# A change to a kernel

A Trainium2 kernel in Tile. Each change is traced through the code before it is run; then its result is given, and at the end why.

## The inputs

From the reference program:

~~~python
kernel_name = 'mk_seq_preln_d2_jaxref_r4_9f7fee'
~~~

The reference program's inputs, by name, type and shape:

~~~text
L0_attn_inputs: float32 [8, 1024, 256]
L0_attn_attn_mask: bool [256, 256]
L0_attn_Wq: float32 [256, 256]
L0_attn_bq: float32 [256]
L0_attn_Wk: float32 [256, 256]
L0_attn_bk: float32 [256]
L0_attn_Wv: float32 [256, 256]
L0_attn_bv: float32 [256]
L0_attn_Wo: float32 [256, 256]
L0_attn_bo: float32 [256]
L0_attn_ln1_g: float32 [256]
L0_attn_ln1_b: float32 [256]
L0_attn_W1: float32 [256, 1024]
L0_attn_b1: float32 [1024]
L0_attn_W2: float32 [1024, 256]
L0_attn_b2: float32 [256]
L0_attn_ln2_g: float32 [256]
L0_attn_ln2_b: float32 [256]
L0_ffn_w1: float32 [256, 1024]
L0_ffn_b1: float32 [1024]
L0_ffn_w2: float32 [1024, 256]
L0_ffn_b2: float32 [256]
L1_attn_W_qkv: float32 [768, 256]
L1_attn_b_qkv: float32 [768]
L1_ffn_w_gate: float32 [704, 256]
L1_ffn_w_up: float32 [704, 256]
L1_ffn_w_down: float32 [256, 704]
~~~

## The kernel

This version passes the check below. Parts that the changes do not touch are left out, as marked.

~~~python
from contextlib import ExitStack
import concourse.bass as bass
import concourse.tile as tile
from concourse import mybir
from concourse._compat import with_exitstack
from concourse.masks import make_block_diagonal, make_identity, make_upper_triangular
F32 = mybir.dt.float32
I32 = mybir.dt.int32
BF16 = mybir.dt.bfloat16
AF = mybir.ActivationFunctionType
ALU = mybir.AluOpType
AX = mybir.AxisListType
P = 128
D = 256
H = 16
DH = D // H
FF = 1024
NF = FF // P
INTER = 704
V_PADS = 5
W_FF = 5
RES = 10
HALVES = 5
LAG = 2
QB = 16
G = 4
GT = G * P
LN_EPS = 1e-5
ATT_EPS = 1e-6
MM_BANKS, TR_BANKS = 6, 2
INTER_TILES = [(t * P, min(P, INTER - t * P)) for t in range((INTER + P - 1) // P)]
class Plan:
    SETS = {AF.Gelu: 1, AF.Exp: 2, AF.Sigmoid: 3, AF.Silu: 4}
    def __init__(self, tc, nc):
        self.tc, self.nc = tc, nc
        self.free = {}
        self.done = {}
        self.by = {}
        self.banks = {}
        self.used = {}
        self.held = set()
        self.last_pe = None
        self.act_set = 0
        self.parts = []
        for name in ("tensor", "vector", "scalar", "gpsimd", "sync"):
            setattr(self, name, Queue(self, name))
    def bank(self, tag, n, tile_):
        name = tile_.tensor.name
        banks = self.banks.setdefault(tag, [])
        if len(banks) == n:
            old = min((b for b in banks if b not in self.held), key=lambda b: self.used[b])
            banks.remove(old)
            self.used[name] = self.used[old]
        else:
            self.used[name] = 0.0
        banks.append(name)
    def bank_free(self, tag, n, count):
        banks = self.banks.get(tag, [])
        if len(banks) + count <= n:
            return 0.0
        times = sorted(self.used[b] for b in banks if b not in self.held)
        k = count - (n - len(banks)) - 1
        return times[k] if k < len(times) else float("inf")
    def took(self, queue, op, args, kw):
        aps = [x for x in list(args) + list(kw.values()) if isinstance(x, bass.AP)]
        outs = [kw["out"] if "out" in kw else aps[0]]
        if kw.get("accum_out") is not None:
            outs.append(kw["accum_out"])
        size = 1
        for ap in aps:
            n = 1
            for d in ap.shape[1:]:
                n *= d
            size = max(size, n)
        after = 0.06
        if queue == "tensor":
            size = 1
            for d in outs[0].shape[1:]:
                size *= d
            cost = size * (0.84e-3 if op == "transpose" else 1.68e-3)
            if op == "matmul" and (kw["lhsT"].shape[-1] <= 32 or kw["lhsT"].shape[0] <= 32):
                cost *= 0.25
            after = 0.2
        elif queue == "vector":
            each = {"reciprocal": 6.2e-3, "tensor_tensor_scan": 2.15e-3}.get(op, 1.05e-3)
            cost = 0.15 + each * size
        elif queue == "scalar":
            cost = 0.2 + 0.95e-3 * size
            for x in args:
                if not isinstance(x, bass.AP) and self.SETS.get(x, self.act_set) != self.act_set:
                    self.act_set = self.SETS[x]
                    cost += 1.3
        elif queue == "gpsimd":
            cost = 0.4 + 1.3e-3 * size
        else:
            cost, after = 0.1, 2.5
        start = self.free.get(queue, 0.0)
        for ap in aps:
            name = ap.tensor.name
            if self.by.get(name) != queue:
                start = max(start, self.done.get(name, 0.0))
            if name not in self.done:
                start = max(start, self.used.get(name, 0.0))
        end = start + cost
        self.free[queue] = end
        for ap in outs:
            self.done[ap.tensor.name] = end + after
            self.by[ap.tensor.name] = queue
        for ap in aps:
            if ap.tensor.name in self.used:
                self.used[ap.tensor.name] = max(self.used[ap.tensor.name], end + after)
    @staticmethod
    def pe(*tiles, mm=0, tr=0, when=None, at=None):
        return "tensor", tiles, mm, tr, when, at
    @staticmethod
    def act(*tiles, when=None, at=None):
        return "scalar", tiles, 0, 0, when, at
    @staticmethod
    def dve(*tiles, when=None, at=None):
        return "vector", tiles, 0, 0, when, at
    def ready(self, need):
        queue, tiles, mm, tr, when, at = need
        if when is not None and not when():
            return None
        t = 0.0
        for x in tiles:
            t = max(t, self.done.get(x.tensor.name, 0.0))
        if mm:
            t = max(t, self.bank_free("mm", MM_BANKS, mm))
        if tr:
            t = max(t, self.bank_free("tr", TR_BANKS, tr))
        return max(t, self.free.get(queue, 0.0) - (0.0 if queue == "tensor" else 0.5))
    def start(self, part, at):
        need = next(part, None)
        if need is not None:
            self.parts.append([part, need, at if need[5] is None else need[5]])
    def run(self):
        while self.parts:
            now = self.free.get("tensor", 0.0)
            best = None
            for part in self.parts:
                t = self.ready(part[1])
                if t is None:
                    continue
                key = (0.0, part[2]) if t <= now else (t - now, part[2])
                if best is None or key < best[0]:
                    best = key, part
            assert best is not None, "every part waits for another"
            if best[0][0] > 0.0:
                self.free["tensor"] = now + best[0][0]
# ... lines 151 to 158 left out
class Queue:
    def __init__(self, plan, name):
        self.plan, self.name = plan, name
        self.engine = getattr(plan.nc, name)
    def __getattr__(self, op):
        method = getattr(self.engine, op)
        def issue(*args, **kw):
            plan = self.plan
            ins = method(*args, **kw)
            if self.name == "tensor":
                if plan.last_pe is not None:
                    plan.tc.add_manual_dep(
                        ins.ins,
                        plan.last_pe,
                        mybir.DependencyInfo(
                            mybir.DependencyClass.NoSync, mybir.DependencyReason.DATA
                        ),
                        reason="order of issue",
                    )
                plan.last_pe = ins.ins.name
            plan.took(self.name, op, args, kw)
            return ins
        return issue
@with_exitstack
def block_stack_kernel(ctx: ExitStack, tc: tile.TileContext, a: dict, out: bass.AP):
    plan = Plan(tc, tc.nc)
    nc, pe, dve, act = plan, plan.pe, plan.dve, plan.act
    x_dram = a["L0_attn_inputs"]
    B, L, _ = x_dram.shape
    NCH = L // P
    NG = NCH // G
    const = ctx.enter_context(tc.tile_pool(name="const", bufs=1))
    big = ctx.enter_context(tc.tile_pool(name="big", bufs=1))
    wk = ctx.enter_context(tc.tile_pool(name="wk", bufs=2))
    sm = ctx.enter_context(tc.tile_pool(name="sm", bufs=4))
    hbm = ctx.enter_context(tc.tile_pool(name="hbm", bufs=1, space=bass.MemoryType.DRAM))
    ps = ctx.enter_context(tc.tile_pool(name="ps", bufs=MM_BANKS, space=bass.MemoryType.PSUM))
    pt = ctx.enter_context(tc.tile_pool(name="pt", bufs=TR_BANKS, space=bass.MemoryType.PSUM))
    def mm_bank():
        bank = ps.tile([P, 512], F32, tag="mm", name="mm")
        plan.bank("mm", MM_BANKS, bank)
        return bank
    def tr_bank():
        bank = pt.tile([P, 4, P], F32, tag="tr", name="tr")
        plan.bank("tr", TR_BANKS, bank)
        return bank
    def temp(tag, name, bufs, width=D):
        t = wk.tile([P, width], F32, tag=tag, name=name, bufs=bufs)
        return t
    def lin(name):
        return temp("lin", name, 6)
    def flow512(name):
        return temp("flow512", name, 9, 512)
    def soft(name):
        return temp("soft", name, 6)
    def soft512(name):
        return temp("soft512", name, 7, 512)
    def kept(shape, name, bufs):
        t = big.tile(shape, F32, tag=name, name=name, bufs=bufs)
        return t
    def small(shape, name, bufs=4):
        t = sm.tile(shape, F32, tag=name, name=name, bufs=bufs)
        return t
    def load_row(name, width):
        t = const.tile([P, width], F32, tag=f"b_{name}", name=f"b_{name}")
        nc.sync.dma_start(out=t, in_=a[name].partition_broadcast(P))
        return t
    def load_tiles(name, width, kt):
        t = const.tile([P, kt, width], F32, tag=f"w_{name}", name=f"w_{name}")
        nc.sync.dma_start(out=t, in_=a[name].rearrange("(k p) n -> p k n", p=P))
        return t
    def load_cols(name, n):
        t = const.tile([P, n], F32, tag=f"c_{name}", name=f"c_{name}")
        nc.sync.dma_start(out=t, in_=a[name])
        return t
    ident = const.tile([P, P], F32, name="ident")
    make_identity(tc.nc, ident)
    triu = const.tile([P, P], F32, name="triu")
    make_upper_triangular(tc.nc, triu)
    bdiag = const.tile([P, P], F32, name="bdiag")
    make_block_diagonal(tc.nc, bdiag, DH)
    parity = const.tile([P, 2], F32, name="parity")
# ... lines 241 to 243 left out
    neghalf = const.tile([P, 1], F32, name="neghalf")
    nc.vector.memset(neghalf, -0.5)
    one = const.tile([P, 1], F32, name="one")
    nc.vector.memset(one, 1.0)
    hsum = const.tile([P, 4, 32], F32, name="hsum")
# ... lines 249 to 253 left out
    pos_i = sm.tile([P, P], I32, tag="e", name="pos_i", bufs=1)
# ... lines 255 to 258 left out
    pos = const.tile([P, P], F32, name="pos")
    nc.vector.tensor_copy(pos, pos_i)
    rpos = const.tile([P, NG, P], F32, name="rpos")
# ... lines 262 to 264 left out
    row_i = const.tile([P, 1], I32, name="row_i")
    nc.gpsimd.iota(row_i, pattern=[[0, 1]], base=0, channel_multiplier=1)
    nc.vector.tensor_scalar(row_i, row_i, 16, None, ALU.bitwise_and)
    src = const.tile([P, 1], F32, name="src")
    nc.vector.tensor_copy(src, row_i)
    nc.vector.tensor_scalar(src, src, 1.0 / 16.0, None, ALU.mult)
    sink = const.tile([P, 1], F32, name="sink")
    nc.vector.tensor_scalar(sink, src, -1.0, 1.0, ALU.mult, ALU.add)
    sign = const.tile([P, 1], F32, name="sign")
    nc.vector.tensor_scalar(sign, src, 2.0, -1.0, ALU.mult, ALU.add)
    upper = const.tile([P, 1], F32, name="upper")
    nc.vector.tensor_scalar(upper, sink, 3e38, 1.0, ALU.mult, ALU.add)
    lower = const.tile([P, 1], F32, name="lower")
    nc.vector.tensor_scalar(lower, upper, -1.0, None, ALU.mult)
    same = const.tile([P, G, 32], F32, name="same")
# ... lines 280 to 282 left out
    front = const.tile([P, G, 32], F32, name="front")
# ... lines 284 to 289 left out
    for i in range(V_PADS):
        v = const.tile([P, H, 32], F32, name=f"v_pad{i}")
        nc.gpsimd.memset(v, 0.0)
        v_pads.append(v)
    def load_x(c):
        x = temp("x", "x", 4)
        s, i = divmod(c, NCH)
        nc.sync.dma_start(out=x, in_=x_dram[s, i * P : (i + 1) * P, :])
        return x
    xs = {c: load_x(c) for c in range(G)}
    wqkv = const.tile([P, 2, 3 * D], F32, name="wqkv")
    bqk1 = const.tile([P, 4], F32, name="bqk1")
# ... lines 302 to 320 left out
    wv3 = const.tile([P, 2, D], F32, name="wv3")
# ... lines 322 to 326 left out
    wqk = const.tile([P, 2, D], F32, name="wqk")
    bqk = const.tile([P, 2], F32, name="bqk")
    wgT = const.tile([P, 2, INTER], F32, name="wgT")
    wuT = const.tile([P, 2, INTER], F32, name="wuT")
    wdT = const.tile([P, len(INTER_TILES), D], F32, name="wdT")
    def ln_stats(src):
        st = small([P, 6], "ln_st")
        nc.vector.bn_stats(st, src)
        mv = small([P, 2], "ln_mv")
        nc.vector.bn_aggr(mv, st)
        ve = small([P, 1], "ln_ve")
        nc.gpsimd.tensor_scalar(ve, mv[:, 1:2], LN_EPS, 1.0, ALU.add, ALU.mult)
        rstd = small([P, 1], "ln_rstd")
        nc.gpsimd.tensor_tensor(rstd, ve, neghalf, ALU.pow)
        return mv[:, 0:1], rstd
    def layernorm(dst, src):
        mean, rstd = ln_stats(src)
        yield dve(rstd)
        nc.vector.tensor_scalar(dst, src, mean, rstd, ALU.subtract, ALU.mult)
    def layernorm_affine(dst, src, gain, shift):
        mean, rstd = ln_stats(src)
        yield dve(rstd)
        nc.vector.scalar_tensor_tensor(src, src, mean, gain, ALU.subtract, ALU.mult)
        nc.vector.scalar_tensor_tensor(dst, src, rstd, shift, ALU.mult, ALU.add)
    def transposed(dst, srcs, copy):
        bank = tr_bank()
        for i, src in enumerate(srcs):
            nc.tensor.transpose(bank[:, i, :], src, ident)
        copy(dst, bank[:, : len(srcs), :])
    def halves(t):
        return [t[:, 0:P], t[:, P : 2 * P]]
    def two(t):
        return t.rearrange("p (k t) -> p k t", k=2)
    def blocks(t, width):
        return t[:, :width].rearrange("p (b e) -> p b e", e=QB)
    def wide(v, rows, nb):
        return v.unsqueeze(2).to_broadcast([rows, nb, QB])
    def fp4(src, width, rows=P):
        nb = width // QB
        src = src[:rows, :width]
        amax = small([P, INTER // QB], "x_amax", 2)[:rows, :nb]
        nc.vector.tensor_reduce(
            amax, blocks(src, width), AX.X, ALU.max, apply_absolute_value=True
        )
        sc = small([P, INTER // QB], "x_s", 3)[:rows, :nb]
        nc.vector.tensor_scalar(sc, amax, 1.0 / 6.0, 1e-12, ALU.mult, ALU.max)
        rc = small([P, INTER // QB], "x_r", 2)[:rows, :nb]
        nc.vector.reciprocal(rc, sc)
        yield dve(rc)
        nc.vector.scalar_tensor_tensor(
            blocks(src, width),
            blocks(src, width),
            1.0 - 2.0**-23,
            wide(rc, rows, nb),
            ALU.mult,
            ALU.mult,
        )
        c = wk.tile([P, INTER], BF16, tag="q_c", name="q_c", bufs=2)[:rows, :width]
        nc.scalar.activation(c, src, AF.Square, scale=(2.0**22 / 6.0) ** 0.5)
        yield dve(c)
        nc.vector.tensor_scalar(c, c, 2.0**22 * 4.0 / 3.0, None, ALU.add)
        nc.vector.tensor_tensor(src, src, c, ALU.add)
        yield dve(src)
        nc.vector.tensor_tensor(src, src, c, ALU.subtract)
        nc.vector.tensor_tensor(
            blocks(src, width), blocks(src, width), wide(sc, rows, nb), ALU.mult
        )
    def fp4_weights():
# ... lines 395 to 409 left out
        for i, (src, turns) in enumerate(pieces):
            for j in range(i, min(i + 3, len(pieces))):
                if j not in raws:
                    ahead = pieces[j][0]
                    raws[j] = soft("w_raw")[: ahead.shape[0], : ahead.shape[1]]
                    nc.sync.dma_start(out=raws[j], in_=ahead)
            rows, width = src.shape
            raw = raws.pop(i)
# ... lines 418 to 424 left out
            for k, (dst, c0, n) in enumerate(turns):
                nc.scalar.copy(dst, bank[:n, k, :rows])
        weights.add("fp4")
    def softmax_weights():
        turned = []
        raws = []
        for i in range(2):
            raw = two(soft512("wqk_raw"))
            raws.append(raw)
            nc.sync.dma_start(
                out=raw,
                in_=a["L1_attn_W_qkv"][:, i * D : (i + 1) * D].rearrange("(k p) n -> p k n", p=P),
            )
        for raw in raws:
            t = two(soft512("wqk_T"))
            for f in range(2):
                yield pe(raw, tr=1, at=1.5)
                transposed(
                    t[:, f, :].rearrange("p (k t) -> p k t", k=2),
# ... lines 444 to 470 left out
    def v_columns(v, pairs):
        return bass.AP(
            tensor=v.tensor,
            offset=v.offset + 64 * pairs.start,
            ap=[list(v.ap[0]), [64, len(pairs)], [64 - DH, 2], [1, DH]],
        )
    weights = set()
    def head_sums(prods):
        bank = mm_bank()[:, :P]
# ... lines 480 to 490 left out
    def spread(packed, tiles):
        flat = hbm.tile([32, GT], F32, tag="packed", name="packed", bufs=4)
        nc.sync.dma_start(out=flat.rearrange("r (t l) -> t r l", l=P), in_=packed)
        out = {}
        for b in tiles:
            t = out[b] = flow512("spread")
            nc.sync.dma_start(
                out=t,
                in_=bass.AP(
                    tensor=flat.tensor,
                    offset=flat.offset + 8 * b * GT,
                    ap=[[GT, 8], [0, DH], [1, GT]],
                ),
            )
        return out
    def running(out, cur, carry, b, first, last):
        nc.vector.tensor_tensor_scan(
            out,
            one.to_broadcast([P, GT]),
            cur,
            ATT_EPS if first else carry[:, b : b + 1],
            ALU.mult,
            ALU.add,
        )
        if not last:
            nc.vector.tensor_copy(carry[:, b : b + 1], out[:, GT - 1 :])
    flows = B * NG
    seqs = [{"past": {"chunks": 0}, "n2T": {}, "vt": {}, "normed": 0} for _ in range(B)]
    groups = [{"res": {}, "hT": {}, "nT": {}, "turned": {}} for _ in range(flows)]
# ... lines 520 to 532 left out
    }
    def half_of(p, kind, half):
        halves_ = groups[p][kind]
        if half not in halves_:
            halves_[half] = two(kept([P, GT], "half", HALVES))
            count["halves"] += 1
        return halves_[half]
    def half_fits(p, kind, half):
        return half in groups[p][kind] or count["halves"] < HALVES
    def turn_half(p, kind, i, src):
        dst = half_of(p, kind, i // 2)
        j = i % 2
        transposed(dst[:, :, j * P : (j + 1) * P], halves(src), nc.scalar.copy)
        turned = groups[p]["turned"]
        turned[kind, i // 2] = turned.get((kind, i // 2), 0) + 1
    def linear_group(p):
        s, g = divmod(p, NG)
        past = seqs[s]["past"]
        first, last = g == 0, g == NG - 1
# ... lines 552 to 554 left out
        n0T = None
        def front(i):
# ... lines 557 to 562 left out
            yield from layernorm(n0, x)
            nc.gpsimd.tensor_tensor(rc, n0, bo, ALU.add)
            if c + G < B * NCH:
                xs[c + G] = load_x(c + G)
            yield pe(n0, tr=1)
            transposed(n0T[:, :, i * P : (i + 1) * P], halves(n0), nc.scalar.copy)
            fronts.append(i)
        fronts = []
        yield dve(at=p, when=lambda: count["v"] == p * G)
        n0T = two(kept([P, 2 * GT], "n0T", 1))
        for i in range(G):
            plan.start(front(i), p + 0.03 * i)
        yield pe(at=p + 0.1, when=lambda: len(fronts) == G and count["linear"] == p * G)
        qk = [kept([P, 2, GT], name, 1) for name in ("q", "k")]
        cur = [qk[b // 2][:, b % 2, :] for b in range(4)]
        for b in (2, 0, 3, 1):
# ... lines 579 to 588 left out
            nc.scalar.activation(cur[b], bank, AF.Sigmoid, bias=bqk1[:, b : b + 1])
# ... lines 590 to 600 left out
        bank = head_sums(prods)
# ... lines 602 to 604 left out
        flow = small([P, P], "flow", 1)
        nc.vector.scalar_tensor_tensor(flow, pos, float(g * GT), r1, ALU.add, ALU.mult)
        weighted = spread(flow, (2, 0, 3, 1))
        for n, b in enumerate((2, 0, 3, 1)):
            other = (b + 2) % 4
            w = weighted[b]
# ... lines 611 to 620 left out
        bank = head_sums(prods)
# ... lines 622 to 626 left out
        nc.scalar.activation(e, e, AF.Exp, scale=sign, accum_out=total)
        yield pe(total, mm=1)
        bank = mm_bank()[:, 0:1]
        nc.tensor.matmul(
# ... lines 631 to 638 left out
        ahead = small([P, 1], "ahead", 2)
        nc.scalar.copy(ahead, bank)
        yield dve(ahead)
        div = small([P, P], "div", 1)
# ... lines 643 to 649 left out
        scale = small([P, P], "scale", 1)
        nc.vector.tensor_tensor(scale, e, div, ALU.mult)
        wide_scale = spread(scale, (0, 1))
        yield pe(scale, tr=1)
        bank = tr_bank()
        nc.tensor.transpose(bank[:, 0, :], scale, ident)
        comp = small([P, G, 32], "comp", 1)
        nc.scalar.copy(comp, bank[:, 0, :].rearrange("p (t r) -> p t r", r=32))
        for i in range(G):
            plan.start(linear_chunk(p, i, n0T, comp, qk), p + 0.55 + 0.03 * i)
        for b in range(2):
            yield dve(wide_scale[b], at=p + 0.58)
            nc.vector.tensor_tensor(cur[b], cur[b], wide_scale[b], ALU.mult)
        groups[p]["scaled"] = True
    def linear_chunk(p, i, n0T, comp, qk):
        s, g = divmod(p, NG)
        past, c = seqs[s]["past"], p * G + i
        here = slice(i * P, (i + 1) * P)
        yield pe(n0T, mm=1, when=lambda: count["v"] == c and c - count["attended"] < V_PADS)
        bank = mm_bank()
# ... lines 670 to 704 left out
        for r in range(4):
# ... lines 706 to 716 left out
            sc = flow512("sc").rearrange("p (n t) -> p n t", n=4)
# ... lines 718 to 724 left out
        end = g == NG - 1 and i == G - 1
        if not end:
            yield pe(tr=1, at=p + 0.66 + 0.06 * i, when=lambda: count["attended"] == c)
            kT = two(lin("k"))
            transposed(kT, [qk[1][:, k, here] for k in range(2)], nc.scalar.copy)
        kv = past.get("kv")
        yield pe(pad, *scores, *([] if kv is None else [kv]), mm=1, when=lambda: count["attended"] == c)
        kv = past.get("kv")
        bank = mm_bank()[:, :D]
# ... lines 734 to 754 left out
        xo = two(lin("xo"))
        nc.scalar.copy(xo, two(bank))
        if not end:
            yield pe(kT, mm=1)
# ... lines 759 to 775 left out
            total = past["kv"] = wk.tile([P, 2, P], F32, tag="kv_sum", name="kv_sum", bufs=2)
# ... lines 777 to 781 left out
        yield pe(xo, mm=1, at=p + 0.7 + 0.06 * i)
        bank = mm_bank()
# ... lines 784 to 800 left out
        turn_half(p, "hT", i, h)
    def linear_attention():
        for p in range(flows):
            yield from linear_group(p)
    def dense():
        behind = []
        def second():
            p, b, half, f, hidden, w = behind.pop(0)
            acc = accs.get((p, b, half))
            yield pe(
                hidden, mm=0 if f else 1, when=None if f else lambda: count["acc"] < 2
            )
            if f == 0:
                acc = accs[p, b, half] = mm_bank()
                plan.held.add(acc.tensor.name)
                count["acc"] += 1
            for c in range(2):
                nc.tensor.matmul(
                    acc[:, c * D : (c + 1) * D],
                    lhsT=hidden[:, c * P : (c + 1) * P],
                    rhs=w[:, D:],
                    start=f == 0 and c == 0,
                    stop=f == NF - 1,
                    skip_group_check=True,
                )
            if f == NF - 1:
                if (b, half) == (1, 1):
                    count["dense"] += 1
                left = [2]
                for j in range(2):
                    norms = (norms_1, norms_2)[b](p, 2 * half + j, acc[:, j * D : (j + 1) * D])
                    plan.start(let_go(norms, acc, left), p + 1 + (2 * b + half + 1) / 4)
        def let_go(norms, acc, left):
            for step, need in enumerate(norms):
                if step == 1:
                    left[0] -= 1
                    if not left[0]:
                        plan.held.discard(acc.tensor.name)
                        count["acc"] -= 1
                yield need
        def weights_ahead():
            for p in range(flows):
                for wa, wb in (("L0_attn_W1", "L0_attn_W2"), ("L0_ffn_w1", "L0_ffn_w2")):
                    for f in 2 * list(range(NF)):
                        w = big.tile([P, 2 * D], F32, tag="w_ff", name="w_ff", bufs=W_FF)
                        cols = slice(f * P, (f + 1) * P)
                        nc.sync.dma_start(
                            out=two(w[:, :D]), in_=a[wa][:, cols].rearrange("(k p) n -> p k n", p=P)
                        )
                        nc.sync.dma_start(out=w[:, D:], in_=a[wb][cols, :])
                        yield w
        accs = {}
        ahead = weights_ahead()
        loaded = [next(ahead) for _ in range(W_FF - LAG)]
        for p in range(flows):
            for b, (kind, ba, func) in enumerate((("hT", b1, AF.Gelu), ("nT", fb1, AF.Relu))):
                for half in range(2):
                    turned = groups[p]["turned"]
                    while behind and turned.get((kind, half)) != 2:
                        yield from second()
                    while len(loaded) < W_FF - LAG:
                        loaded.append(next(ahead))
                    for f in range(NF):
                        yield pe(
                            at=p + 1 + (16 * b + 8 * half + f) / 32,
                            when=lambda: turned.get((kind, half)) == 2,
                        )
# ... lines 868 to 879 left out
                        hidden = temp("hidden", "hidden", LAG + 2)
# ... lines 881 to 884 left out
                        if len(behind) > LAG:
                            yield from second()
                            loaded.extend(w for w in [next(ahead, None)] if w is not None)
        while behind:
            yield from second()
    def norms_1(p, i, acc):
        s, c = divmod(p * G + i, NCH)
        xc = groups[p]["res"][i]
        xr = temp("norm", "xr", 4)
        nc.sync.dma_start(out=xr, in_=x_dram[s, c * P : (c + 1) * P, :])
        nc.gpsimd.tensor_tensor(xr, xr, ln2b, ALU.add)
        yield dve(acc)
        u = temp("norm", "u", 4)
        nc.vector.tensor_tensor(u, acc, xc, ALU.add)
        yield from layernorm_affine(xc, u, ln2g, xr)
        yield dve(xc)
        n = temp("norm", "n", 4)
        yield from layernorm(n, xc)
        nc.gpsimd.tensor_tensor(xc, xc, fb2, ALU.add)
        yield pe(n, tr=1, when=lambda: half_fits(p, "nT", i // 2))
        turn_half(p, "nT", i, n)
    def norms_2(p, i, acc):
        s, g = divmod(p, NG)
        q, xc = seqs[s], groups[p]["res"][i]
        yield dve(acc)
        nc.vector.tensor_tensor(xc, acc, xc, ALU.add)
        yield dve(xc)
        n = temp("norm", "n", 4)
        yield from layernorm(n, xc)
        kept_rows = hbm.tile([P, D], F32, tag="rows", name="rows", bufs=3 * NCH)
        nc.sync.dma_start(out=kept_rows, in_=xc)
        q["rows", g * G + i] = kept_rows
        count["res"] -= 1
        yield pe(n, tr=1, when=lambda: s < 2 or count["asked"] >= (s - 1) * NCH)
        if g not in q["n2T"]:
            q["n2T"][g] = two(kept([P, 2 * GT], "n2T", 4))
        n2 = q["n2T"][g]
        here = slice(i * P, (i + 1) * P)
        transposed(n2[:, :, here], halves(n), nc.scalar.copy)
        yield pe(n2, mm=1, when=lambda: s < 2 or count["valued"] >= (s - 1) * NCH)
        if g not in q["vt"]:
            q["vt"][g] = kept([P, G, D], "vt", 4)
        bank = mm_bank()
        for k in range(2):
            nc.tensor.matmul(
                bank[:, :D], lhsT=n2[:, k, here], rhs=wv3[:, k, :], start=k == 0, stop=k == 1
            )
        nc.vector.tensor_tensor(q["vt"][g][:, i, :], bank[:, :D], bsv, ALU.add)
        q["normed"] += 1
    def soft_chunk(cc):
# ... lines 935 to 938 left out
        at = 3 + cc / 4
        yield pe(mm=1, when=lambda: count["asked"] == cc and count["asked"] - count["valued"] < 2)
        rows = temp("rows", "rows", 4)
        nc.sync.dma_start(out=rows, in_=q["rows", c])
        qT = two(soft("qT"))
        bank = mm_bank()
# ... lines 945 to 953 left out
        for e in range(2):
# ... lines 955 to 958 left out
        banks = []
        for kb in range(NG):
            yield pe(qT, mm=1)
            bank = mm_bank()
            plan.held.add(bank.tensor.name)
# ... lines 964 to 975 left out
        for kb in range(NG):
# ... lines 977 to 981 left out
            plan.held.discard(banks[kb].tensor.name)
        probT = []
        for kb in range(NG):
            yield pe(prob[kb], tr=1, at=at + 0.25)
            tp = soft512("probT").rearrange("p (k t) -> p k t", k=G)
            transposed(
# ... lines 988 to 996 left out
        bank = mm_bank()
# ... lines 998 to 1013 left out
        yield pe(n, tr=1, at=at + 0.5, when=lambda: "fp4" in weights)
        xqT = two(soft("xqT"))
        transposed(xqT, halves(n), nc.scalar.copy)
        yield pe(xqT, when=lambda: cc - count["out"] < 3)
        hid = temp("hid", "hid", 3, INTER)
        for j0 in range(0, INTER, INTER // 2):
# ... lines 1020 to 1031 left out
            nc.scalar.activation(hid[:, cols], gb, AF.Silu)
            nc.vector.tensor_tensor(hid[:, cols], hid[:, cols], ub, ALU.mult)
# ... lines 1034 to 1036 left out
        for half in range(2):
# ... lines 1038 to 1043 left out
            if half == 0:
# ... lines 1045 to 1049 left out
        bank = mm_bank()
# ... lines 1051 to 1062 left out
        nc.sync.dma_start(out=out[s, c * P : (c + 1) * P, :], in_=y)
    def softmax_and_fp4():
        for cc in range(B * NCH):
            q = seqs[cc // NCH]
            yield dve(
                at=3 + cc / 4,
                when=lambda: q["normed"] == NCH and cc - count["out"] < 4 and "softmax" in weights,
            )
            plan.start(soft_chunk(cc), 3 + cc / 4)
    for part in (linear_attention(), dense(), softmax_and_fp4(), fp4_weights(), softmax_weights()):
# ... lines 1073 to 1088 left out
def program(arrays):
    import concourse.bacc as bacc
    nc = bacc.Bacc("TRN2", target_bir_lowering=False, num_devices=1)
    args = {
        n: nc.dram_tensor(f"in_{n}_dram", v.shape, mybir.dt.from_np(v.dtype), kind="ExternalInput").ap()
        for n, v in arrays.items()
    }
    out = nc.dram_tensor("out_0_dram", arrays["L0_attn_inputs"].shape, F32, kind="ExternalOutput").ap()
    with tile.TileContext(nc) as tc:
        block_stack_kernel(tc, args, out)
    return nc
def kernel(**inputs):
    from concourse.bass_utils import run_bass_kernel_spmd
    arrays = layout(inputs)
    nc = program(arrays)
    r = run_bass_kernel_spmd(nc, [{f"in_{n}_dram": v for n, v in arrays.items()}], core_ids=[0])
    return r.results[0]["out_0_dram"]
~~~

## The check

Each version is built for the chip and then run in the instruction-level simulator with its race detector on. The run must end, and the outputs must be finite and agree with the reference within bounds. A version can fail by a data race, a semaphore race, a deadlock, NaN or inf, wrong values, a read of memory that it has not written, or a refusal by the build. The simulator fills memory that was never written with NaN and refuses most reads of bytes that still belong to an earlier tile. Tile gives a tile its slot at its first write; tiles of one tag take their slots in the order in which the code first writes them, while other ready work may be reordered; a deadlock over slots is found when the kernel is built.

## Change 1, to the kernel above

~~~diff
--- before.py
+++ after.py
@@ -29,6 +29,7 @@
 ATT_EPS = 1e-6
 MM_BANKS, TR_BANKS = 6, 2
 INTER_TILES = [(t * P, min(P, INTER - t * P)) for t in range((INTER + P - 1) // P)]
+PINNED = ("tensor", "sync", "vector", "scalar", "gpsimd")
 class Plan:
     SETS = {AF.Gelu: 1, AF.Exp: 2, AF.Sigmoid: 3, AF.Silu: 4}
     def __init__(self, tc, nc):
@@ -39,7 +40,8 @@
         self.banks = {}
         self.used = {}
         self.held = set()
-        self.last_pe = None
+        self.kept = set()
+        self.last = {}
         self.act_set = 0
         self.parts = []
         for name in ("tensor", "vector", "scalar", "gpsimd", "sync"):
@@ -54,6 +56,11 @@
         else:
             self.used[name] = 0.0
         banks.append(name)
+        self.held.add(name)
+    def keep(self, tile_):
+        self.kept.add(tile_.tensor.name)
+    def let_go(self, tile_):
+        self.held.discard(tile_.tensor.name)
     def bank_free(self, tag, n, count):
         banks = self.banks.get(tag, [])
         if len(banks) + count <= n:
@@ -93,7 +100,7 @@
         elif queue == "gpsimd":
             cost = 0.4 + 1.3e-3 * size
         else:
-            cost, after = 0.1, 2.5
+            cost, after = 0.4, 2.2
         start = self.free.get(queue, 0.0)
         for ap in aps:
             name = ap.tensor.name
@@ -107,8 +114,10 @@
             self.done[ap.tensor.name] = end + after
             self.by[ap.tensor.name] = queue
         for ap in aps:
-            if ap.tensor.name in self.used:
-                self.used[ap.tensor.name] = max(self.used[ap.tensor.name], end + after)
+            name = ap.tensor.name
+            self.used[name] = max(self.used.get(name, 0.0), end + after)
+            if queue != "tensor" and name not in self.kept:
+                self.held.discard(name)
     @staticmethod
     def pe(*tiles, mm=0, tr=0, when=None, at=None):
         return "tensor", tiles, mm, tr, when, at
@@ -116,15 +125,20 @@
     def act(*tiles, when=None, at=None):
         return "scalar", tiles, 0, 0, when, at
     @staticmethod
+    def dma(*tiles, when=None, at=None, unused=()):
+        return "sync", tiles, 0, 0, when, at, unused
+    @staticmethod
     def dve(*tiles, when=None, at=None):
         return "vector", tiles, 0, 0, when, at
     def ready(self, need):
-        queue, tiles, mm, tr, when, at = need
+        queue, tiles, mm, tr, when, at = need[:6]
         if when is not None and not when():
             return None
         t = 0.0
         for x in tiles:
             t = max(t, self.done.get(x.tensor.name, 0.0))
+        for x in need[6:] and need[6]:
+            t = max(t, self.used.get(x.tensor.name, 0.0))
         if mm:
             t = max(t, self.bank_free("mm", MM_BANKS, mm))
         if tr:
@@ -140,9 +154,9 @@
             best = None
             for part in self.parts:
                 t = self.ready(part[1])
-                if t is None:
+                if t is None or t == float("inf"):
                     continue
-                key = (0.0, part[2]) if t <= now else (t - now, part[2])
+                key = max(t - now, 0.0), part[1][0] == "tensor", part[2]
                 if best is None or key < best[0]:
                     best = key, part
             assert best is not None, "every part waits for another"
@@ -165,24 +179,24 @@
         def issue(*args, **kw):
             plan = self.plan
             ins = method(*args, **kw)
-            if self.name == "tensor":
-                if plan.last_pe is not None:
+            if self.name in PINNED:
+                if self.name in plan.last:
                     plan.tc.add_manual_dep(
                         ins.ins,
-                        plan.last_pe,
+                        plan.last[self.name],
                         mybir.DependencyInfo(
                             mybir.DependencyClass.NoSync, mybir.DependencyReason.DATA
                         ),
                         reason="order of issue",
                     )
-                plan.last_pe = ins.ins.name
+                plan.last[self.name] = ins.ins.name
             plan.took(self.name, op, args, kw)
             return ins
         return issue
 @with_exitstack
 def block_stack_kernel(ctx: ExitStack, tc: tile.TileContext, a: dict, out: bass.AP):
     plan = Plan(tc, tc.nc)
-    nc, pe, dve, act = plan, plan.pe, plan.dve, plan.act
+    nc, pe, dve, act, dma = plan, plan.pe, plan.dve, plan.act, plan.dma
     x_dram = a["L0_attn_inputs"]
     B, L, _ = x_dram.shape
     NCH = L // P
@@ -352,6 +366,7 @@
         bank = tr_bank()
         for i, src in enumerate(srcs):
             nc.tensor.transpose(bank[:, i, :], src, ident)
+        yield dve(bank) if copy == nc.vector.tensor_copy else act(bank)
         copy(dst, bank[:, : len(srcs), :])
     def halves(t):
         return [t[:, 0:P], t[:, P : 2 * P]]
@@ -382,6 +397,7 @@
             ALU.mult,
         )
         c = wk.tile([P, INTER], BF16, tag="q_c", name="q_c", bufs=2)[:rows, :width]
+        yield act(src)
         nc.scalar.activation(c, src, AF.Square, scale=(2.0**22 / 6.0) ** 0.5)
         yield dve(c)
         nc.vector.tensor_scalar(c, c, 2.0**22 * 4.0 / 3.0, None, ALU.add)
@@ -411,6 +427,7 @@
             for j in range(i, min(i + 3, len(pieces))):
                 if j not in raws:
                     ahead = pieces[j][0]
+                    yield dma()
                     raws[j] = soft("w_raw")[: ahead.shape[0], : ahead.shape[1]]
                     nc.sync.dma_start(out=raws[j], in_=ahead)
             rows, width = src.shape
@@ -422,6 +439,7 @@
             bank = tr_bank()
             for k, (dst, c0, n) in enumerate(turns):
                 nc.tensor.transpose(bank[:n, k, :rows], raw[:, c0 : c0 + n], ident[:rows, :rows])
+            yield act(bank)
             for k, (dst, c0, n) in enumerate(turns):
                 nc.scalar.copy(dst, bank[:n, k, :rows])
         weights.add("fp4")
@@ -431,6 +449,7 @@
         for i in range(2):
             raw = two(soft512("wqk_raw"))
             raws.append(raw)
+            yield dma(at=0.5)
             nc.sync.dma_start(
                 out=raw,
                 in_=a["L1_attn_W_qkv"][:, i * D : (i + 1) * D].rearrange("(k p) n -> p k n", p=P),
@@ -439,7 +458,7 @@
             t = two(soft512("wqk_T"))
             for f in range(2):
                 yield pe(raw, tr=1, at=1.5)
-                transposed(
+                yield from transposed(
                     t[:, f, :].rearrange("p (k t) -> p k t", k=2),
                     [raw[:, k, f * P : (f + 1) * P] for k in range(2)],
                     nc.scalar.copy,
@@ -490,9 +509,11 @@
         return bank
     def spread(packed, tiles):
         flat = hbm.tile([32, GT], F32, tag="packed", name="packed", bufs=4)
+        yield dma(packed)
         nc.sync.dma_start(out=flat.rearrange("r (t l) -> t r l", l=P), in_=packed)
         out = {}
         for b in tiles:
+            yield dma(flat)
             t = out[b] = flow512("spread")
             nc.sync.dma_start(
                 out=t,
@@ -542,7 +563,7 @@
     def turn_half(p, kind, i, src):
         dst = half_of(p, kind, i // 2)
         j = i % 2
-        transposed(dst[:, :, j * P : (j + 1) * P], halves(src), nc.scalar.copy)
+        yield from transposed(dst[:, :, j * P : (j + 1) * P], halves(src), nc.scalar.copy)
         turned = groups[p]["turned"]
         turned[kind, i // 2] = turned.get((kind, i // 2), 0) + 1
     def linear_group(p):
@@ -562,11 +583,12 @@
             n0 = temp("n0", "n0", 2)
             yield from layernorm(n0, x)
             nc.gpsimd.tensor_tensor(rc, n0, bo, ALU.add)
+            yield pe(n0, tr=1)
+            yield from transposed(n0T[:, :, i * P : (i + 1) * P], halves(n0), nc.scalar.copy)
+            fronts.append(i)
             if c + G < B * NCH:
+                yield dma(unused=(x,))
                 xs[c + G] = load_x(c + G)
-            yield pe(n0, tr=1)
-            transposed(n0T[:, :, i * P : (i + 1) * P], halves(n0), nc.scalar.copy)
-            fronts.append(i)
         fronts = []
         yield dve(at=p, when=lambda: count["v"] == p * G)
         n0T = two(kept([P, 2 * GT], "n0T", 1))
@@ -586,6 +608,7 @@
                     start=k == 0,
                     stop=k == 1,
                 )
+            yield act(bank)
             nc.scalar.activation(cur[b], bank, AF.Sigmoid, bias=bqk1[:, b : b + 1])
         prods = [None] * 4
         for n, b in enumerate((2, 0, 3, 1)):
@@ -604,7 +627,7 @@
         nc.vector.reciprocal(r1, bank)
         flow = small([P, P], "flow", 1)
         nc.vector.scalar_tensor_tensor(flow, pos, float(g * GT), r1, ALU.add, ALU.mult)
-        weighted = spread(flow, (2, 0, 3, 1))
+        weighted = yield from spread(flow, (2, 0, 3, 1))
         for n, b in enumerate((2, 0, 3, 1)):
             other = (b + 2) % 4
             w = weighted[b]
@@ -624,6 +647,7 @@
         nc.vector.tensor_tensor(e, bank, rpos[:, g, :], ALU.mult)
         nc.vector.tensor_scalar(e, e, upper, lower, ALU.min, ALU.max)
         total = small([P, 1], "total", 2)
+        yield act(e)
         nc.scalar.activation(e, e, AF.Exp, scale=sign, accum_out=total)
         yield pe(total, mm=1)
         bank = mm_bank()[:, 0:1]
@@ -636,6 +660,7 @@
             if not first:
                 nc.vector.tensor_tensor(total, total, past["total"], ALU.add)
             past["total"] = total
+        yield act(bank)
         ahead = small([P, 1], "ahead", 2)
         nc.scalar.copy(ahead, bank)
         yield dve(ahead)
@@ -649,18 +674,21 @@
         nc.vector.scalar_tensor_tensor(e, r1, sink, e, ALU.mult, ALU.add)
         scale = small([P, P], "scale", 1)
         nc.vector.tensor_tensor(scale, e, div, ALU.mult)
-        wide_scale = spread(scale, (0, 1))
+        def scaled():
+            wide_scale = yield from spread(scale, (0, 1))
+            for b in range(2):
+                yield dve(wide_scale[b])
+                nc.vector.tensor_tensor(cur[b], cur[b], wide_scale[b], ALU.mult)
+            groups[p]["scaled"] = True
         yield pe(scale, tr=1)
         bank = tr_bank()
         nc.tensor.transpose(bank[:, 0, :], scale, ident)
+        yield act(bank)
         comp = small([P, G, 32], "comp", 1)
         nc.scalar.copy(comp, bank[:, 0, :].rearrange("p (t r) -> p t r", r=32))
+        plan.start(scaled(), p + 0.55)
         for i in range(G):
             plan.start(linear_chunk(p, i, n0T, comp, qk), p + 0.55 + 0.03 * i)
-        for b in range(2):
-            yield dve(wide_scale[b], at=p + 0.58)
-            nc.vector.tensor_tensor(cur[b], cur[b], wide_scale[b], ALU.mult)
-        groups[p]["scaled"] = True
     def linear_chunk(p, i, n0T, comp, qk):
         s, g = divmod(p, NG)
         past, c = seqs[s]["past"], p * G + i
@@ -714,6 +742,7 @@
                     start=True,
                     stop=True,
                 )
+            yield dve(bank)
             sc = flow512("sc").rearrange("p (n t) -> p n t", n=4)
             nc.vector.tensor_tensor(
                 sc,
@@ -726,7 +755,7 @@
         if not end:
             yield pe(tr=1, at=p + 0.66 + 0.06 * i, when=lambda: count["attended"] == c)
             kT = two(lin("k"))
-            transposed(kT, [qk[1][:, k, here] for k in range(2)], nc.scalar.copy)
+            yield from transposed(kT, [qk[1][:, k, here] for k in range(2)], nc.scalar.copy)
         kv = past.get("kv")
         yield pe(pad, *scores, *([] if kv is None else [kv]), mm=1, when=lambda: count["attended"] == c)
         kv = past.get("kv")
@@ -752,6 +781,7 @@
                         stop=k == 1 and e == 1,
                         skip_group_check=True,
                     )
+        yield act(bank)
         xo = two(lin("xo"))
         nc.scalar.copy(xo, two(bank))
         if not end:
@@ -798,7 +828,7 @@
             at=p + 0.74 + 0.06 * i,
             when=lambda: half_fits(p, "hT", i // 2) and count["dense"] >= p - 1,
         )
-        turn_half(p, "hT", i, h)
+        yield from turn_half(p, "hT", i, h)
     def linear_attention():
         for p in range(flows):
             yield from linear_group(p)
@@ -812,7 +842,7 @@
             )
             if f == 0:
                 acc = accs[p, b, half] = mm_bank()
-                plan.held.add(acc.tensor.name)
+                plan.keep(acc)
                 count["acc"] += 1
             for c in range(2):
                 nc.tensor.matmul(
@@ -823,47 +853,54 @@
                     stop=f == NF - 1,
                     skip_group_check=True,
                 )
+            seconds[0] += 1
             if f == NF - 1:
                 if (b, half) == (1, 1):
                     count["dense"] += 1
                 left = [2]
-                for j in range(2):
-                    norms = (norms_1, norms_2)[b](p, 2 * half + j, acc[:, j * D : (j + 1) * D])
-                    plan.start(let_go(norms, acc, left), p + 1 + (2 * b + half + 1) / 4)
-        def let_go(norms, acc, left):
-            for step, need in enumerate(norms):
-                if step == 1:
+                def taken():
                     left[0] -= 1
                     if not left[0]:
-                        plan.held.discard(acc.tensor.name)
+                        plan.let_go(acc)
                         count["acc"] -= 1
-                yield need
-        def weights_ahead():
+                for j in range(2):
+                    norms = (norms_1, norms_2)[b]
+                    plan.start(
+                        norms(p, 2 * half + j, acc[:, j * D : (j + 1) * D], taken),
+                        p + 1 + (2 * b + half + 1) / 4,
+                    )
+        def load_weights():
+            ws, n = [], 0
             for p in range(flows):
                 for wa, wb in (("L0_attn_W1", "L0_attn_W2"), ("L0_ffn_w1", "L0_ffn_w2")):
                     for f in 2 * list(range(NF)):
+                        yield dma(
+                            at=p + 0.9 + n % 32 / 32,
+                            when=lambda: n < W_FF + seconds[0],
+                            unused=ws[n - W_FF :][:1] if n >= W_FF else (),
+                        )
                         w = big.tile([P, 2 * D], F32, tag="w_ff", name="w_ff", bufs=W_FF)
                         cols = slice(f * P, (f + 1) * P)
                         nc.sync.dma_start(
                             out=two(w[:, :D]), in_=a[wa][:, cols].rearrange("(k p) n -> p k n", p=P)
                         )
                         nc.sync.dma_start(out=w[:, D:], in_=a[wb][cols, :])
-                        yield w
+                        ws.append(w)
+                        loaded.append(w)
+                        n += 1
+        loaded, seconds = [], [0]
+        plan.start(load_weights(), 0.9)
         accs = {}
-        ahead = weights_ahead()
-        loaded = [next(ahead) for _ in range(W_FF - LAG)]
         for p in range(flows):
             for b, (kind, ba, func) in enumerate((("hT", b1, AF.Gelu), ("nT", fb1, AF.Relu))):
                 for half in range(2):
                     turned = groups[p]["turned"]
                     while behind and turned.get((kind, half)) != 2:
                         yield from second()
-                    while len(loaded) < W_FF - LAG:
-                        loaded.append(next(ahead))
                     for f in range(NF):
                         yield pe(
                             at=p + 1 + (16 * b + 8 * half + f) / 32,
-                            when=lambda: turned.get((kind, half)) == 2,
+                            when=lambda: turned.get((kind, half)) == 2 and loaded,
                         )
                         inT = groups[p][kind][half]
                         w = loaded.pop(0)
@@ -877,6 +914,7 @@
                                 start=k == 0,
                                 stop=k == 1,
                             )
+                        yield act(bank)
                         hidden = temp("hidden", "hidden", LAG + 2)
                         nc.scalar.activation(hidden, bank, func, bias=ba[:, f : f + 1])
                         behind.append((p, b, half, f, hidden, w))
@@ -884,34 +922,37 @@
                             count["halves"] -= 1
                         if len(behind) > LAG:
                             yield from second()
-                            loaded.extend(w for w in [next(ahead, None)] if w is not None)
         while behind:
             yield from second()
-    def norms_1(p, i, acc):
+    def norms_1(p, i, acc, taken):
         s, c = divmod(p * G + i, NCH)
         xc = groups[p]["res"][i]
+        yield dma()
         xr = temp("norm", "xr", 4)
         nc.sync.dma_start(out=xr, in_=x_dram[s, c * P : (c + 1) * P, :])
         nc.gpsimd.tensor_tensor(xr, xr, ln2b, ALU.add)
         yield dve(acc)
         u = temp("norm", "u", 4)
         nc.vector.tensor_tensor(u, acc, xc, ALU.add)
+        taken()
         yield from layernorm_affine(xc, u, ln2g, xr)
         yield dve(xc)
         n = temp("norm", "n", 4)
         yield from layernorm(n, xc)
         nc.gpsimd.tensor_tensor(xc, xc, fb2, ALU.add)
         yield pe(n, tr=1, when=lambda: half_fits(p, "nT", i // 2))
-        turn_half(p, "nT", i, n)
-    def norms_2(p, i, acc):
+        yield from turn_half(p, "nT", i, n)
+    def norms_2(p, i, acc, taken):
         s, g = divmod(p, NG)
         q, xc = seqs[s], groups[p]["res"][i]
         yield dve(acc)
         nc.vector.tensor_tensor(xc, acc, xc, ALU.add)
+        taken()
         yield dve(xc)
         n = temp("norm", "n", 4)
         yield from layernorm(n, xc)
         kept_rows = hbm.tile([P, D], F32, tag="rows", name="rows", bufs=3 * NCH)
+        yield dma(xc)
         nc.sync.dma_start(out=kept_rows, in_=xc)
         q["rows", g * G + i] = kept_rows
         count["res"] -= 1
@@ -920,7 +961,7 @@
             q["n2T"][g] = two(kept([P, 2 * GT], "n2T", 4))
         n2 = q["n2T"][g]
         here = slice(i * P, (i + 1) * P)
-        transposed(n2[:, :, here], halves(n), nc.scalar.copy)
+        yield from transposed(n2[:, :, here], halves(n), nc.scalar.copy)
         yield pe(n2, mm=1, when=lambda: s < 2 or count["valued"] >= (s - 1) * NCH)
         if g not in q["vt"]:
             q["vt"][g] = kept([P, G, D], "vt", 4)
@@ -929,6 +970,7 @@
             nc.tensor.matmul(
                 bank[:, :D], lhsT=n2[:, k, here], rhs=wv3[:, k, :], start=k == 0, stop=k == 1
             )
+        yield dve(bank)
         nc.vector.tensor_tensor(q["vt"][g][:, i, :], bank[:, :D], bsv, ALU.add)
         q["normed"] += 1
     def soft_chunk(cc):
@@ -938,8 +980,6 @@
         n2T, vt = q["n2T"], q["vt"]
         at = 3 + cc / 4
         yield pe(mm=1, when=lambda: count["asked"] == cc and count["asked"] - count["valued"] < 2)
-        rows = temp("rows", "rows", 4)
-        nc.sync.dma_start(out=rows, in_=q["rows", c])
         qT = two(soft("qT"))
         bank = mm_bank()
         for e in range(2):
@@ -951,6 +991,7 @@
                     start=k == 0,
                     stop=k == 1,
                 )
+        yield act(bank)
         for e in range(2):
             nc.scalar.activation(
                 qT[:, e, :], bank[:, e * P : (e + 1) * P], AF.Identity, bias=bqk[:, e : e + 1]
@@ -960,7 +1001,7 @@
         for kb in range(NG):
             yield pe(qT, mm=1)
             bank = mm_bank()
-            plan.held.add(bank.tensor.name)
+            plan.keep(bank)
             for e in range(2):
                 nc.tensor.matmul(
                     bank, lhsT=qT[:, e, :], rhs=n2T[kb][:, e, :], start=e == 0, stop=e == 1
@@ -979,12 +1020,15 @@
             nc.scalar.activation(
                 prob[kb], banks[kb], AF.Exp, bias=nmax, accum_out=sums[:, kb : kb + 1]
             )
-            plan.held.discard(banks[kb].tensor.name)
+            plan.let_go(banks[kb])
+        yield dma()
+        rows = temp("rows", "rows", 4)
+        nc.sync.dma_start(out=rows, in_=q["rows", c])
         probT = []
         for kb in range(NG):
             yield pe(prob[kb], tr=1, at=at + 0.25)
             tp = soft512("probT").rearrange("p (k t) -> p k t", k=G)
-            transposed(
+            yield from transposed(
                 tp,
                 [prob[kb][:, j * P : (j + 1) * P] for j in range(G)],
                 nc.scalar.copy if kb % 2 else nc.vector.tensor_copy,
@@ -1013,7 +1057,7 @@
         yield from fp4(n, D)
         yield pe(n, tr=1, at=at + 0.5, when=lambda: "fp4" in weights)
         xqT = two(soft("xqT"))
-        transposed(xqT, halves(n), nc.scalar.copy)
+        yield from transposed(xqT, halves(n), nc.scalar.copy)
         yield pe(xqT, when=lambda: cc - count["out"] < 3)
         hid = temp("hid", "hid", 3, INTER)
         for j0 in range(0, INTER, INTER // 2):
@@ -1029,7 +1073,9 @@
                         start=k == 0,
                         stop=k == 1,
                     )
+            yield act(gb)
             nc.scalar.activation(hid[:, cols], gb, AF.Silu)
+            yield dve(hid)
             nc.vector.tensor_tensor(hid[:, cols], hid[:, cols], ub, ALU.mult)
         yield dve(hid)
         yield from fp4(hid, INTER)
@@ -1041,6 +1087,7 @@
             bank = tr_bank()
             for k, (f0, rows_) in enumerate(tiles):
                 nc.tensor.transpose(bank[:rows_, k, :], hid[:, f0 : f0 + rows_], ident)
+            yield act(bank)
             if half == 0:
                 nc.scalar.copy(hqT[0], bank)
             else:
@@ -1060,6 +1107,7 @@
         yield dve(bank)
         y = soft("y")
         nc.vector.tensor_tensor(y, bank[:, :D], rows, ALU.add)
+        yield dma(y)
         nc.sync.dma_start(out=out[s, c * P : (c + 1) * P, :], in_=y)
     def softmax_and_fp4():
         for cc in range(B * NCH):
~~~

### Trace

1. Hunks in order.
- `PINNED` names five queues, and `last` replaces `last_pe`.
- `bank` marks each new PSUM bank held. `keep` and `let_go` are new, and `took` discards a hold at the first non-tensor access.
- The DMA cost model changes. `dma(..., unused=)` is new, and `ready` and `run` change their key.
- `issue` adds a NoSync edge on all five queues.
- `transposed`, `spread` and `turn_half` become generators.
- Yields are added before evacuations and DMAs (tags q_c, soft, soft512, flow512, lin, hidden, norm, rows).
- The `load_x` call in `front` and the `rows` load move later.
- `wide_scale` moves into a part `scaled()`.
- `w_ff` loads become the part `load_weights`, with `seconds` and `loaded`.
- `let_go` over norms becomes `taken()`.
No tile shape and no `bufs` value changes.

2. Legality. `ins.ins` was used on tensor results; now vector, scalar, gpsimd and sync results are read the same way. No new engine instruction or operand appears, only moved ones. No new PSUM access by gpsimd or DMA appears, which the Trainium skill forbids. SBUF totals do not move.

3. Does a call of a function that became a generator stay bare, so that its body never runs? The printed calls are `yield from transposed(` in `softmax_weights`, `turn_half`, `front`, `linear_chunk` (kT), `norms_2` and `soft_chunk` (probT, xqT). `turn_half` is called in `linear_chunk` and `norms_1`, both with `yield from`. `spread` is called twice, both with `yield from`. The printed calls are all converted.

4. `copy == nc.vector.tensor_copy`: `Queue.__getattr__` builds a new `issue` closure at each access, so the comparison is always False and `act(bank)` is yielded even for a vector copy. That value only feeds the time estimate; `copy(dst, bank[...])` still runs on the queue passed in. Harmless for data.

5. Holds on banks. A transient bank is held from `bank()` until `self.held.discard(name)` at a non-tensor access. Can `min(...)` meet an empty list? `bank_free` returns inf when too few unheld banks exist, and `run` now skips inf, so a part with `mm=1` waits. Two accumulators are limited by `count["acc"] < 2`. Four more banks stay for the rest, and each transient bank has an evacuating part that needs no bank. Scores use `plan.keep(bank)`, so a first read does not drop the hold, and `plan.let_go(banks[kb])` follows the Exp. `gb` and `ub` need 352 columns each, so one 512-column bank cannot hold both; `ub` stays held until its vector read after `yield dve(hid)`. Gates before some `mm_bank()` calls are left out.

6. Accumulator: `taken()` runs after the add that reads `acc` in each norms part, and `left` starts at 2, so the hold ends only after both halves are read in code. The next accumulator's matmul waits on the reads through Tile's tracking of the slot.

7. `w_ff`, five slots. Loads n = 0..4 pass `n < 5 + seconds[0]` with 0 seconds. Load 5 needs seconds = 1, which means `second()` has read weight 0. At f = 0, 1, 2, `behind` grows to 3 and one second runs. Before weight n is popped, seconds is n-2, and n < n+3 holds. A middle trip n = 40 has seconds 38. A drain of `behind` by `second()` only raises the count. So each overwritten tile has its last PE read earlier in code; the DMA waits backwards only. `loaded` must be non-empty, and the loader never depends on the very popping it feeds. Closed by `when=lambda: n < W_FF + seconds[0]`.

8. `load_x`: four slots for x. `fronts.append(i)` now precedes `xs[c + G] = load_x(c + G)`. Could a next front look up a missing key? It starts at `count["v"] == p * G` for the next p, after all four chunks' values, long after `dma(unused=(x,))` is ready; non-tensor needs also go first in the key. The x read lies in the same front before the reload.

9. `rows` load: q["rows", c] is stored by `norms_2` before `q["normed"] += 1`, and a soft chunk starts only at `q["normed"] == NCH`. The DRAM tile is written earlier in code, so the read is ordered by Tile. Four slots against `cc - count["out"] < 4`. The write precedes the read.

10. `scaled()`: `scale` (one slot) is read by a DMA in a separate part. `groups[p]["scaled"]` is still set after both multiplications, as before; the chunk line that tests it is left out. The PE transpose of the same `scale` is a read only, so the two do not conflict.

11. Pinned order against slots. An edge in code order on all queues is acyclic when each new tile's first write lies, in code, after the last access of the tile it replaces. Places where more tiles than slots could be open: `n0` (2 slots, 4 fronts). Front i's write needs rstd_i: two gpsimd ops of about 0.4 each, plus the `rc` add of about 0.73, so by the model writes are spaced by 0.8 or more. Front 0's transpose is ready about 0.5 after its write, before front 2's. If PE is occupied, the third `n0` write waits on DVE for a transpose later in code; that transpose itself needs only n0_0 and the PE predecessors, so a cycle needs a PE predecessor that waits on a later DVE instruction. Possible, not shown.

12. `flow512` (9 slots): each chunk opens four `sc`. `yield dve(bank)` adds a point at which chunks can interleave. Alternation is limited by DVE at about 0.69 per `sc` and by the lower `at` of the earlier chunk, so two chunks open gives eight. Gates in left-out lines are not seen here; a third chunk is not shown.

13. `norm` (4 slots): two `norms_1` parts open xr, xr, u, u, then n after their last reads. `half_fits` after a released hT half leaves at most three of five halves in use, so n is not detained there. `norms_2` with s >= 2 may detain n until `asked`; while that lasts a pinned sync DMA of `xr` could block later DMAs. Soft chunks of the first sequence begin a sequence earlier, which makes this unlikely.

14. Weighing. No data path loses its writer, and Tile still draws every semaphore from accesses, so races and NaN have no printed source. The riskiest place is a slot cycle under the five pinned queues (steps 11 to 13), possible only for particular plan orders; the printed gates close the weight, accumulator and bank cases. The forecast is a pass, with a build-time deadlock as the main alternative.

Verdict before the run: it passes the check (chance of passing: 57 in 100).

### Result

The version deadlocked.

~~~text
DeadlockException: Deadlock detected!
Tile n0_3105 (needed by I-3159, InstTensorScalarPtr from kernel.py::181) is waiting for a slot of tag 'n0' (without tag= or offset=, a tile's tag is its name) of pool 'wk' (bufs=2); all of that tag's slots are held by n0_2804, n0_2978.
Tile w_ff_3243 (needed by I-3244, InstDMACopy from kernel.py::181) is waiting for a slot of tag 'w_ff' (without tag= or offset=, a tile's tag is its name) of pool 'big' (bufs=5); all of that tag's slots are held by w_ff_2839, w_ff_2879, w_ff_2907, w_ff_2974, w_ff_3193.
If the tiles on a line above must be live at the same time, raise bufs= for their tag or give some of them another tag.
  line 1151, in kernel: nc = program(arrays)
  line 1145, in program: with tile.TileContext(nc) as tc:
~~~

## Trying a fix

Step 11 found it: I-3159 writes n0_3105 while n0_2804 and n0_2978 fill bufs=2; nothing bounds four fronts, and w_ff_3243 queues behind. An `n0` opening can get a gate on earlier last reads. Layernorm statistics, fp4 scratch and norm share the slip; a gate keeps pinning and bufs.

~~~diff
--- before.py
+++ after.py
@@ -344,4 +344,5 @@
     wuT = const.tile([P, 2, INTER], F32, name="wuT")
     wdT = const.tile([P, len(INTER_TILES), D], F32, name="wdT")
+    opened = {"ln": 0, "fp4": 0, "norm": 0}
     def ln_stats(src):
         st = small([P, 6], "ln_st")
@@ -355,12 +356,18 @@
         return mv[:, 0:1], rstd
     def layernorm(dst, src):
+        yield dve(when=lambda: opened["ln"] < 4)
+        opened["ln"] += 1
         mean, rstd = ln_stats(src)
         yield dve(rstd)
         nc.vector.tensor_scalar(dst, src, mean, rstd, ALU.subtract, ALU.mult)
+        opened["ln"] -= 1
     def layernorm_affine(dst, src, gain, shift):
+        yield dve(when=lambda: opened["ln"] < 4)
+        opened["ln"] += 1
         mean, rstd = ln_stats(src)
         yield dve(rstd)
         nc.vector.scalar_tensor_tensor(src, src, mean, gain, ALU.subtract, ALU.mult)
         nc.vector.scalar_tensor_tensor(dst, src, rstd, shift, ALU.mult, ALU.add)
+        opened["ln"] -= 1
     def transposed(dst, srcs, copy):
         bank = tr_bank()
@@ -378,4 +385,6 @@
         return v.unsqueeze(2).to_broadcast([rows, nb, QB])
     def fp4(src, width, rows=P):
+        yield dve(when=lambda: opened["fp4"] < 2)
+        opened["fp4"] += 1
         nb = width // QB
         src = src[:rows, :width]
@@ -408,4 +417,5 @@
             blocks(src, width), blocks(src, width), wide(sc, rows, nb), ALU.mult
         )
+        opened["fp4"] -= 1
     def fp4_weights():
         pieces = []
@@ -581,4 +591,5 @@
             count["res"] += 1
             rc = groups[p]["res"][i] = kept([P, D], "res", RES)
+            yield dve(when=lambda: i - len(fronts) < 2)
             n0 = temp("n0", "n0", 2)
             yield from layernorm(n0, x)
@@ -928,5 +939,6 @@
         s, c = divmod(p * G + i, NCH)
         xc = groups[p]["res"][i]
-        yield dma()
+        yield dma(when=lambda: opened["norm"] < 3)
+        opened["norm"] += 2
         xr = temp("norm", "xr", 4)
         nc.sync.dma_start(out=xr, in_=x_dram[s, c * P : (c + 1) * P, :])
@@ -937,4 +949,5 @@
         taken()
         yield from layernorm_affine(xc, u, ln2g, xr)
+        opened["norm"] -= 1
         yield dve(xc)
         n = temp("norm", "n", 4)
@@ -943,4 +956,5 @@
         yield pe(n, tr=1, when=lambda: half_fits(p, "nT", i // 2))
         yield from turn_half(p, "nT", i, n)
+        opened["norm"] -= 1
     def norms_2(p, i, acc, taken):
         s, g = divmod(p, NG)
@@ -949,5 +963,6 @@
         nc.vector.tensor_tensor(xc, acc, xc, ALU.add)
         taken()
-        yield dve(xc)
+        yield dve(xc, when=lambda: opened["norm"] < 4)
+        opened["norm"] += 1
         n = temp("norm", "n", 4)
         yield from layernorm(n, xc)
@@ -963,4 +978,5 @@
         here = slice(i * P, (i + 1) * P)
         yield from transposed(n2[:, :, here], halves(n), nc.scalar.copy)
+        opened["norm"] -= 1
         yield pe(n2, mm=1, when=lambda: s < 2 or count["valued"] >= (s - 1) * NCH)
         if g not in q["vt"]:
~~~

At most two n0 tiles are open in code order, so a third write follows every access of a released one, and w_ff loads move again. The other gates bound statistics by four, fp4 scratch by two and norm by four. They shift the plan's order; flow512 and soft tags, whose openings lie partly in left-out lines, may still overflow, and that second fault weighs heavily. Chance of passing: 57 in 100.

The patched version passed the check.

The run confirms that the patched version builds and passes; it was not run on a chip. The `n0` gate closes the shown slot cycle with all five queues pinned, giving up some overlap between fronts. No gate was tested alone, so neither the need nor the effect of those on layernorm, fp4 and `norm` is proven. The try's bounds for these three count only the openings that the patch touches; whether left-out lines open further tiles of those tags cannot be seen here. `flow512` has no printed slot gate and is the next place to look.

## Why change 1 failed

The rule that decides the case is in the message and in the check's terms: a tile's first write waits until a slot of its tag is released. On a queue pinned to traced order, everything traced behind that write waits with it. The build deadlocks when, for every tile that holds a slot of the tag, its last access, or pinned work ahead of that access, needs something behind the write. Tracing the write after those last accesses rules this out if the first writes of every tag keep that order. The message names the tiles that wait; it does not name the instruction at which `tensor` stands. Before the change only `tensor` was pinned, so ready vector work could pass a waiting `n0` write and let the older front's transposes proceed.

On a chip. The build stops while the instructions are being ordered, so no program exists and nothing reaches a chip.

The trace in hindsight. Step 11 found the right tag and mechanism but left it "Possible, not shown". Its estimate "Front 0's transpose is ready about 0.5 after its write, before front 2's" gives readiness, not the order of tracing. Its statement that the transpose "needs only n0_0 and the PE predecessors" is false, because the transpose also writes a new bank of tag `tr`. The printed key `max(t - now, 0.0), part[1][0] == "tensor", part[2]` puts a tensor part behind every equally ready vector part. `ready` has no term for an `n0` slot, so nothing printed kept the third write behind the first transpose.

Step 7's traced order for `w_ff` holds, but a matmul that is earlier in code can still be one that cannot run. Step 8's "non-tensor needs also go first in the key" holds only between equally ready parts, and step 11 did not apply it to the `n0` write and the transpose. Step 14 then forecast a pass with that cycle unclosed; the patched version closes it with a count of fronts.

To carry over. When a change pins several engine queues to traced order, check for each tag whether the planner can trace a new tile's first write before the last access of the tile whose slot it needs. Where it can, show that this access and the pinned work ahead of it need nothing behind that write. An estimate of times does not close that; a gate or a slot count does.
